# A change to a kernel

A Trainium2 kernel in raw Bass. Each change is traced through the code before it is run; then its result is given, and at the end why.

## The inputs

From the reference program:

~~~python
kernel_name = 'mk_sandwich_d1_jaxref_r8_e0248d'
_drawn_inputs = setup_inputs
def setup_inputs(seed: int=0):
    np.random.seed(seed)
    _w = jnp.asarray
    def _L0_attn_setup():
        import jax, jax.numpy as jnp
        import numpy as np
        B, T, C = (4, 512, 128)
        key = jax.random.key(seed)
        ks = jax.random.split(key, 6)
        s = 1.0 / np.sqrt(C)
        x = jax.random.normal(ks[0], (B, T, C), dtype=jnp.float32)
        Wi = jax.random.uniform(ks[1], (C, C), jnp.float32, -s, s)
        bi = jax.random.uniform(ks[2], (C,), jnp.float32, -s, s)
        Wr = jax.random.uniform(ks[3], (C, C), jnp.float32, -s, s)
        br = jax.random.uniform(ks[4], (C,), jnp.float32, -s, s)
        cap_lambda = jax.random.uniform(ks[5], (1,), jnp.float32, 0.9, 0.999)
        return {'x': x, 'Wi': Wi, 'bi': bi, 'Wr': Wr, 'br': br, 'cap_lambda': cap_lambda}
    _L0_attn_in = _L0_attn_setup()
    def _L0_ffn_setup():
        import jax, jax.numpy as jnp
        import numpy as np
        E = 32
        K = 4
        H = 128
        I = 96
        ROUTED_SCALING_FACTOR = 1.0
        key = jax.random.key(seed)
        k0, k1, k2, k3, k4, k5 = jax.random.split(key, 6)
        return {'hidden_states': jax.random.normal(k0, (1, 256, H), jnp.float32), 'gate_w': jax.random.normal(k1, (E, H), jnp.float32) * 0.02, 'w1': jax.random.normal(k2, (E, H, I), jnp.float32) * 0.02, 'w3': jax.random.normal(k3, (E, H, I), jnp.float32) * 0.02, 'w2': jax.random.normal(k4, (E, I, H), jnp.float32) * 0.02, 'e_bias': jax.random.normal(k5, (E,), jnp.float32) * 0.02}
    _L0_ffn_in = _L0_ffn_setup()
    _d = {'L0_attn_x': _L0_attn_in['x'], 'L0_attn_Wi': _L0_attn_in['Wi'], 'L0_attn_bi': _L0_attn_in['bi'], 'L0_attn_Wr': _L0_attn_in['Wr'], 'L0_attn_br': _L0_attn_in['br'], 'L0_attn_cap_lambda': _L0_attn_in['cap_lambda'], 'L0_ffn_gate_w': _L0_ffn_in['gate_w'], 'L0_ffn_w1': _L0_ffn_in['w1'], 'L0_ffn_w3': _L0_ffn_in['w3'], 'L0_ffn_w2': _L0_ffn_in['w2'], 'L0_ffn_e_bias': _L0_ffn_in['e_bias']}
    _x0 = _d['L0_attn_x']
    _d['L0_attn_x'] = jax.random.normal(jax.random.fold_in(jax.random.key(seed), 1), (16, 256, 128), dtype=_x0.dtype)
    del _x0
    return _d
def setup_inputs(seed=0):
    import zlib
    import numpy as np
    out = dict(_drawn_inputs(seed))
    spreads = {}
    factors = {'L0_attn_br': 4.451}
    for name, (base, spread) in spreads.items():
        noise = np.random.default_rng([zlib.crc32(name.encode()), seed]).standard_normal(out[name].shape)
        drawn = base * np.exp(spread * noise) if base else spread * noise
        out[name] = jnp.asarray(drawn.astype(out[name].dtype))
    for name, factor in factors.items():
        out[name] = (out[name] * factor).astype(out[name].dtype)
    return out
~~~

## The kernel

This version passes the check below. Parts that the changes do not touch are left out, as marked.

~~~python
from contextlib import ExitStack
import concourse.bass as bass
# ... lines 3 to 9 stand in the diff
U32 = mybir.dt.uint32
I32 = mybir.dt.int32
P = 128
EPS = 1e-5
K = 4
GT = 4
HALVES = 2
SLOTS = 4
DVE_TABLES = 26
def sandwich_kernel(nc: bass.Bass, x, Wi, bi, Wr, br, cap, gate_w, w1, w3, w2, e_bias, out, xs, ys):
    B, T, C = x.shape
    E, _, I = w1.shape
    TILES = B * T // P
    G = TILES // GT
    GH = G // HALVES
# ... lines 25 to 28 left out
    MAX_BLOCKS = ys[0].shape[0] // P
# ... lines 30 to 32 left out
    with ExitStack() as ctx:
        def sb(name, shape, dt=F32):
            return ctx.enter_context(nc.sbuf_tensor(name, shape, dt))
        def sem(name):
            return ctx.enter_context(nc.semaphore(name))
        bank = [ctx.enter_context(nc.psum_tensor(f"bank{i}", [P, 512], F32)) for i in range(8)]
        ps_xnT, ps_zi, ps_zr, ps_h, ps_x2T, ps_logit, ps_pos = bank[:7]
        ps_setup = bank[7]
        ps_xbT, ps_gu, ps_aT, ps_y = (bank[2 * i:2 * i + 2] for i in range(4))
        wi_raw, wr_raw, gate_raw = sb("wi_raw", [P, C]), sb("wr_raw", [P, C]), sb("gate_raw", [E, C])
# ... lines 43 to 50 stand in the diff
        ebias = sb("ebias", [P, E])
        ident = sb("ident", [P, P])
        before = sb("before", [P, P], BF16)
        ones = sb("ones", [P, P], BF16)
# ... lines 55 to 88 left out
        xb = sb("xb", [P, SLOTS, C])
        xbT_h, xbT_l = sb("xbT_h", [C, 2, 2, P], F16), sb("xbT_l", [C, 2, 2, P], F16)
        act_t, silu2, act_a = (sb(n, [P, 2, 2, I]) for n in ("act_t", "silu2", "act_a"))
        act_h, act_l = sb("act_h", [P, 2, 2, I], F16), sb("act_l", [P, 2, 2, I], F16)
        aT, yb = sb("aT", [I, 2, 2, 2, P], F16), sb("yb", [P, 2, 2, C])
        yk = [sb(f"yk{h}", [P, TH, K, C]) for h in range(HALVES)]
        w13_raw = yk[1][:].rearrange("p t k c -> p (t k c)")[:, 0:E * 2 * I].rearrange("p (e w i) -> p e w i", e=E, w=2)
# ... lines 96 to 102 stand in the diff
        v_var1, a_std1, v_rstd1, v_shift1, a_xn, pe_xnT, a_xnT, pe_z, a_t, a_at, a_at2, a_gate = (sem(n) for n in (
            "v_var1", "a_std1", "v_rstd1", "v_shift1", "a_xn", "pe_xnT", "a_xnT", "pe_z", "a_t", "a_at", "a_at2", "a_gate"))
        v_gated, v_gx, v_scan, pe_h = (sem(n) for n in ("v_gated", "v_gx", "v_scan", "pe_h"))
        v_sth, v_varh, a_stdh, v_rstdh, v_shifth, a_hn, v_x1, v_st2, v_var2, a_std2, v_st1 = (sem(n) for n in (
            "v_sth", "v_varh", "a_stdh", "v_rstdh", "v_shifth", "a_hn", "v_x1", "v_st2", "v_var2", "a_std2", "v_st1"))
        v_rstd2, v_shift2, a_xn2, pe_x2T, a_x2T, a_x2c, pe_logit, a_th = (sem(n) for n in (
            "v_rstd2", "v_shift2", "a_xn2", "pe_x2T", "a_x2T", "a_x2c", "pe_logit", "a_th"))
        v_biased, v_top, v_top_i, v_top_f, v_hot, v_mask, v_add4, v_seen = (sem(n) for n in (
            "v_biased", "v_top", "v_top_i", "v_top_f", "v_hot", "v_mask", "v_add4", "v_seen"))
        v_chosen, v_wsel, v_wscore, v_wsum, v_winv, v_wt = (sem(n) for n in (
            "v_chosen", "v_wsel", "v_wscore", "v_wsum", "v_winv", "v_wt"))
        pe_pos, v_pos, v_picked, v_rowf, v_row = (sem(n) for n in ("pe_pos", "v_pos", "v_picked", "v_rowf", "v_row"))
        l_act, l_tab, l_mix = (sem(n) for n in ("l_act", "l_tab", "l_mix"))
        s_scat = [sem(f"s_scat{h}") for h in range(HALVES)]
        v_pack = sem("v_pack")
        pe_cnt, v_tcol, pe_tab, v_tab = sem("pe_cnt"), sem("v_tcol"), sem("pe_tab"), sem("v_tab")
        s_fill = [sem(f"s_fill{h}") for h in range(HALVES)]
        s_tail = [sem(f"s_tail{h}") for h in range(HALVES)]
        s_xb = [[sem(f"s_xb{h}_{u}") for u in range(SLOTS)] for h in range(HALVES)]
        s_ys = [[sem(f"s_ys{h}_{p}") for p in range(2)] for h in range(HALVES)]
        b_xT, b_xh, b_xl, b_gu, b_tanh, b_silu, b_act, b_ah, b_al, b_aT, b_aTc, b_y, b_yc = (
            [sem(f"{n}{h}") for h in range(HALVES)] for n in (
                "b_xT", "b_xh", "b_xl", "b_gu", "b_tanh", "b_silu", "b_act", "b_ah", "b_al", "b_aT", "b_aTc", "b_y", "b_yc"))
        v_wmax, pe_wmax, v_wrow, pe_wrow, v_wscale, a_wh, v_wl = (sem(n) for n in (
            "v_wmax", "pe_wmax", "v_wrow", "pe_wrow", "v_wscale", "a_wh", "v_wl"))
        s_yk = [sem(f"s_yk{g}") for g in range(G)]
        c_ve, c_std, c_rstd, s_fin, c_fin = (sem(n) for n in ("c_ve", "c_std", "c_rstd", "s_fin", "c_fin"))
        s_out = sem("s_out")
# ... lines 131 to 138 left out
        def steps_value(eng, h):
            eng.wait_ge(v_tab, h + 1)
            return eng.value_load(steps_of[h][0:1, 0:1], min_val=TH * K // SLOTS - 3, max_val=MAX_BLOCKS // SLOTS - 3)
        def rows_loader(eng, name, n):
            regs = [eng.alloc_register(f"{name}{i}") for i in range(n)]
            def load(table, at, top):
                eng.load(regs, table[0:1, bass.ds(at, n)])
# ... lines 146 to 149 left out
        def zero_tails(eng, load_four, h):
            eng.wait_ge(v_tab, h + 1)
            with eng.Fori(0, E // 4) as e:
                for r in load_four(tail_of[h], e * 4, E * REGION - P):
                    eng.dma_start(xs[h][bass.ds(r, P), :], zeros[:]).then_inc(s_tail[h], 16)
        block = ctx.enter_context(nc.Block())
        @block.sync
        def _(sp):
            sp.dma_start(x_sb[:, 0:GT, :], x_rows[:, 0:GT, :]).then_inc(s_x, 16)
            sp.dma_start(wi_raw[:], Wi).then_inc(s_wmix, 16)
            sp.dma_start(wr_raw[:], Wr).then_inc(s_wmix, 16)
            sp.dma_start(gate_raw[:], gate_w).then_inc(s_wmix, 16)
            with nc.allow_non_contiguous_dma(reason="one bias per channel"):
                sp.dma_start(bias_i[:], bi.rearrange("(p a) -> p a", a=1)).then_inc(s_small, 16)
                sp.dma_start(bias_r[:], br.rearrange("(p a) -> p a", a=1)).then_inc(s_small, 16)
                sp.dma_start(decay[:, 0:1], cap.rearrange("(a b) -> a b", a=1).to_broadcast([P, 1])).then_inc(s_small, 16)
                sp.dma_start(ebias[:], e_bias.rearrange("(a b) -> a b", a=1).to_broadcast([P, E])).then_inc(s_small, 16)
            for g in range(1, G):
                sp.wait_ge(s_x, 16 * g)
                sp.dma_start(x_sb[:, g * GT:(g + 1) * GT, :], x_rows[:, g * GT:(g + 1) * GT, :]).then_inc(s_x, 16)
            sp.wait_ge(s_const, 2)
            for h in range(HALVES):
                sp.dma_start(xs[h][E * REGION:E * REGION + SLOTS * P, :].rearrange("(n p) c -> p n c", p=P),
                             zeros[:].unsqueeze(1).to_broadcast([P, SLOTS, C])).then_inc(s_fill[h], 16)
                sp.dma_start(ys[h].rearrange("(n p) c -> p n c", p=P)[:, TH * K:, :],
                             zeros[:].unsqueeze(1).to_broadcast([P, MAX_BLOCKS - TH * K, C])).then_inc(s_fill[h], 16)
            four = rows_loader(sp, "row", SLOTS)
            def blocks(h, most_before):
                sp.wait_ge(s_fill[h], 32)
                sp.wait_ge(s_tail[h], 16 * E)
                sp.wait_ge(s_scat[h], 16 * TH * K)
                most = steps_value(sp, h)
# ... lines 182 to 211 stand in the diff
            for h in range(HALVES):
                most_before = blocks(h, most_before)
            for h in range(HALVES):
                for g in range(h * GH, h * GH + GH):
                    sp.wait_ge(c_fin, g + 1)
                    sp.dma_start(out_rows[:, g * GT:(g + 1) * GT, :], x_sb[:, g * GT:(g + 1) * GT, :]).then_inc(s_out, 16)
            sp.wait_ge(s_out, 16 * G)
        @block.gpsimd
        def _(pool):
            pool.memset(zeros[:], 0.0).then_inc(s_const, 1)
            pool.memset(ident[:], 0.0).then_inc(s_z0, 1)
# ... lines 223 to 228 left out
            pool.memset(wmax[:], 0.0)
# ... lines 230 to 233 left out
            pool.affine_select(out=ident[:], in_=ident[:], compare_op=ALU.not_equal, fill=1.0, base=0,
# ... lines 235 to 237 left out
            for h in range(HALVES):
                for g in range(h * GH, h * GH + GH):
                    pool.wait_ge(v_row, g + 1)
                    pool.wait_ge(a_x2c, g + 1)
                    for j in range(GT):
                        for k in range(K):
                            pool.indirect_dma_start(
                                out=xs[h], out_offset=bass.IndirectOffsetOnAxis(
                                    ap=row_xs[:, (g * GT + j) * K + k:(g * GT + j) * K + k + 1], axis=0),
                                in_=xn2_all[:, g * GT + j, :],
                                in_offset=None).then_inc(s_scat[h], 16)
                if h:
                    zero_tails(pool, rows_loader(pool, "tail", 4), h)
            for h in range(HALVES):
# ... lines 252 to 258 stand in the diff
                        for k in range(K):
                            pool.indirect_dma_start(
                                out=yk[h][:, g * GT + j - h * TH, k, :], out_offset=None, in_=ys[h],
                                in_offset=bass.IndirectOffsetOnAxis(ap=row_ys[:, (g * GT + j) * K + k:(g * GT + j) * K + k + 1], axis=0),
                            ).then_inc(s_yk[g], 16)
        @block.scalar
# ... lines 265 to 273 stand in the diff
            act.wait_ge(l_act, 2)
            act.activation(decay[:, 3:4], decay[:, 2:3], ACT.Ln, bias=1.0).then_inc(s_decay, 1)
            act.mul(bias_i[:], bias_i[:], 0.5)
            act.mul(bias_r[:], bias_r[:], 0.5).then_inc(s_bias, 1)
# ... lines 278 to 280 left out
            def norm(out, source, rstd, shift):
                for j in range(GT):
                    ins = act.activation(out[:, j, :], source(j), ACT.Identity, bias=shift[:, j:j + 1], scale=rstd[:, j:j + 1])
                return ins
            def norm_first(g):
                act.wait_ge(v_shift1, g + 1)
                ge(act, pe_xnT, g)
                norm(xn, lambda j: x_sb[:, bass.ds(g * GT + j, 1), :].rearrange("p a c -> p (a c)"),
                     rstd1, shift1).then_inc(a_xn, 1)
            def copy_first(g):
# ... lines 291 to 293 left out
                act.copy(xnT[:], ps_xnT[:]).then_inc(a_xnT, 1)
            def gates(g):
                act.wait_ge(pe_z, g + 1)
                act.activation(ti[:], ps_zi[:], ACT.Tanh, bias=bias_i[:], scale=0.5)
                act.activation(tr[:], ps_zr[:], ACT.Tanh, bias=bias_r[:], scale=0.5).then_inc(a_t, 1)
                act.wait_ge(a_t, g + 1)
                ge(act, v_scan, g)
                act.activation(at[:], tr[:], ACT.Exp, bias=decay[:, 5:6], scale=decay[:, 5:6]).then_inc(a_at, 1)
# ... lines 302 to 306 left out
            def root(g):
                act.wait_ge(a_at2, g + 1)
                act.activation(bq[:], at2[:], ACT.Sqrt, bias=decay[:, 4:5], scale=-0.25).then_inc(a_gate, 1)
# ... lines 310 to 318 left out
            def norm_second(g):
# ... lines 320 to 322 left out
                norm(xn2, lambda j: x_sb[:, bass.ds(g * GT + j, 1), :].rearrange("p a c -> p (a c)"),
                     rstd2, shift2).then_inc(a_xn2, 1)
            def copy_second(g):
                act.wait_ge(pe_x2T, g + 1)
                ge(act, pe_logit, g)
                act.copy(xn2T[:], ps_x2T[:]).then_inc(a_x2T, 1)
            def keep_second(g):
                act.wait_ge(a_xn2, g + 1)
                act.copy(xn2_all[:, bass.ds(g * GT, GT), :], xn2[:]).then_inc(a_x2c, 1)
            def scores(g):
                act.wait_ge(pe_logit, g + 1)
                ge(act, v_chosen, g)
                act.activation(th[:].rearrange("p j e -> p (j e)"), ps_logit[:, 0:GT * E], ACT.Tanh,
                               scale=0.5).then_inc(a_th, 1)
            def step(s, mix, nxt, old, sec, rt):
                if rt:
                    scores(s - 3)
                if mix:
                    gates(s)
                if nxt:
                    std_first(s + 1)
                if mix:
                    root(s)
                if old:
                    std_mixed(s - 1)
                if sec:
                    std_second(s - 2)
                    norm_second(s - 2)
                if old:
                    norm_mixed(s - 1)
                if nxt:
                    norm_first(s + 1)
                if sec:
                    copy_second(s - 2)
                if nxt:
                    copy_first(s + 1)
                if sec:
                    keep_second(s - 2)
            std_first(0)
            norm_first(0)
# ... lines 363 to 375 stand in the diff
                    wait_apart(act, b_y[h - 1], most_before * 2 + 6)
                most_before = most
# ... lines 378 to 383 stand in the diff
                            act.wait_ge(b_y[h], t - 5)
                        act.copy(aT[:, p, :, :, :].rearrange("i b f t -> i (b f t)"),
                                 ps_aT[p][0:I, :].bitcast(F16)[:, 0:4 * P]).then_inc(b_aTc[h], 1)
# ... lines 387 to 395 stand in the diff
                            "t (b w i) -> t b w i", b=2, w=2)[:, :, 0, :], ACT.Tanh, scale=wscale[:, 2:3]).then_inc(b_tanh[h], 1)
                for t in range(6):
                    slot(t, t % 2, stages(t))
# ... lines 399 to 405 stand in the diff
                act.activation(std3[:, g % 2, :], mv3[:, g % 2, :, 1], ACT.Sqrt, bias=eps_c[:]).then_inc(c_std, 1)
        @block.vector
        def _(dve):
            def bn(source, st):
# ... lines 410 to 416 left out
            def x_tile(g):
                return lambda j: x_sb[:, bass.ds(g * GT + j, 1), :].rearrange("p a c -> p (a c)")
            def stats_first(g):
                wait_apart(dve, s_x, 16 * (g + 1))
# ... lines 421 to 428 left out
            def shift(g, v_rstd, r, mv, out, v_shift):
                dve.wait_ge(v_rstd, g + 1)
                dve.scalar_tensor_tensor(out=out[:], in0=mv[:, :, 0], scalar=-1.0, in1=r[:],
                                         op0=ALU.mult, op1=ALU.mult).then_inc(v_shift, 1)
            def recur(g):
                dve.wait_ge(a_gate, g + 1)
                dve.scalar_tensor_tensor(out=gated[:], in0=ti[:], scalar=1.0, in1=xnT[:],
                                         op0=ALU.add, op1=ALU.mult).then_inc(v_gated, 1)
                dve.wait_ge(v_gated, g + 1)
                dve.tensor_tensor(gx[:], bq[:], gated[:], ALU.mult).then_inc(v_gx, 1)
            def scan(g):
                dve.wait_ge(v_gx, g + 1)
                ge(dve, pe_h, g)
                for t in range(0, GC, SEQ):
                    ins = dve.tensor_tensor_scan(hT[:, t:t + SEQ], at[:, t:t + SEQ], gx[:, t:t + SEQ], 0.0,
                                                 ALU.mult, ALU.add)
                ins.then_inc(v_scan, 1)
            def add_mixed(g):
                dve.wait_ge(a_hn, g + 1)
                dve.tensor_tensor(x_sb[:, bass.ds(g * GT, GT), :], x_sb[:, bass.ds(g * GT, GT), :], hn[:],
                                  ALU.add).then_inc(v_x1, 1)
            def choose(g):
                dve.wait_ge(a_th, g + 1)
                dve.scalar_tensor_tensor(out=biased[:], in0=th[:], scalar=0.5,
                                         in1=ebias_half[:].unsqueeze(1).to_broadcast([P, GT, E]),
                                         op0=ALU.mult, op1=ALU.add).then_inc(v_biased, 1)
# ... lines 455 to 464 left out
            def one_hot(g):
                dve.wait_ge(v_top_f, g + 1)
                dve.tensor_tensor(hot_all[:, bass.ds(g * GT, GT), :, :],
                                  iota_e[:].unsqueeze(1).unsqueeze(1).to_broadcast([P, GT, K, E]),
                                  top_f[:].unsqueeze(3).to_broadcast([P, GT, K, E]), ALU.is_equal).then_inc(v_hot, 1)
            def masks(g):
                wait_apart(dve, v_hot, g + 1)
                ge(dve, pe_pos, g)
                with nc.allow_low_precision(reason="a mask of zeros and ones"):
                    dve.tensor_reduce(mask[:], hot_all[:, bass.ds(g * GT, GT), :, :].rearrange("p j k e -> p j e k"),
                                      AX_X, ALU.add).then_inc(v_mask, 1)
            def weights_chosen(g):
                dve.tensor_tensor(chosen[:], hot_all[:, bass.ds(g * GT, GT), :, :],
                                  th[:].unsqueeze(2).to_broadcast([P, GT, K, E]), ALU.mult).then_inc(v_chosen, 1)
            def count(g, reset=0):
                dve.wait_ge(v_mask, g + 1)
                dve.tensor_reduce(add4[:], mask[:].rearrange("p j e -> p e j"), AX_X, ALU.add).then_inc(v_add4, 1)
                dve.wait_ge(v_chosen, g + 1)
                dve.tensor_reduce(wsel[:], chosen[:], AX_X, ALU.add).then_inc(v_wsel, 1)
# ... lines 484 to 487 left out
                with nc.allow_low_precision(reason="counts of at most 16"):
                    dve.tensor_tensor(seen[:], seen[:], add4[:], ALU.add).then_inc(v_seen, 1)
            def rows(g):
                dve.wait_ge(v_pos, g + 1)
                dve.tensor_tensor(picked[:], hot_all[:, bass.ds(g * GT, GT), :, :],
                                  pos[:].unsqueeze(2).to_broadcast([P, GT, K, E]), ALU.mult).then_inc(v_picked, 1)
                dve.wait_ge(v_wsel, g + 1)
                dve.tensor_scalar(wscore[:], wsel[:], 0.5, 0.5, ALU.mult, ALU.add).then_inc(v_wscore, 1)
                wait_apart(dve, v_picked, g + 1)
                group = row_f[:, bass.ds(g * GT, GT), :]
                dve.tensor_reduce(group, picked[:], AX_X, ALU.add).then_inc(v_rowf, 1)
                dve.wait_ge(v_wscore, g + 1)
                dve.tensor_reduce(wsum[:], wscore[:], AX_X, ALU.add).then_inc(v_wsum, 1)
                dve.wait_ge(v_rowf, g + 1)
                dve.tensor_copy(row_xs[:, bass.ds(g * GT * K, GT * K)].rearrange("p (j k) -> p j k", j=GT),
# ... lines 503 to 509 stand in the diff
                if nxt:
                    stats_first(s + 1)
                if old:
                    wait_apart(dve, v_sth, s)
                    aggregate(sth, mvh).then_inc(v_varh, 1)
                if rt:
                    choose(s - 3)
                if nxt:
                    var_first(s + 1)
                if rt:
# ... lines 520 to 522 left out
                    dve.tensor_copy(top_f[:], top_i[:, :, 0:K]).then_inc(v_top_f, 1)
                if rt:
                    one_hot(s - 3)
                    masks(s - 3)
# ... lines 527 to 532 stand in the diff
                    dve.wait_ge(v_winv, s - 2)
                    dve.tensor_tensor(wt_all[:, bass.ds((s - 3) * GT, GT), :], wscore[:],
                                      winv[:].unsqueeze(2).to_broadcast([P, GT, K]), ALU.mult).then_inc(v_wt, 1)
                if old:
                    rstd(s - 1, a_stdh, rstdh, stdh, v_rstdh)
                if sec:
                    shift(s - 2, v_rstd2, rstd2, mv2, shift2, v_shift2)
                if nxt:
                    rstd(s + 1, a_std1, rstd1, std1, v_rstd1)
                if old:
                    shift(s - 1, v_rstdh, rstdh, mvh, shifth, v_shifth)
                if nxt:
                    shift(s + 1, v_rstd1, rstd1, mv1, shift1, v_shift1)
                if mix:
                    recur(s)
                if mix:
                    scan(s)
                if old:
# ... lines 551 to 555 left out
            def tables(h):
                n = [h * DVE_TABLES + 1]
                def link(ins):
                    n[0] += 1
                    ins.then_inc(l_tab, 1)
                    dve.wait_ge(l_tab, n[0])
                dve.wait_ge(pe_cnt, h + 1)
                link(dve.tensor_copy(cnt[:], ps_pos[:, 128:128 + E]))
# ... lines 564 to 566 left out
                link(dve.tensor_scalar(cnt_up[:], cnt[:], float(P - 1), None, ALU.add))
                link(dve.tensor_scalar(nblk_i[:], cnt_up[:], 7, None, ALU.logical_shift_right))
                link(dve.tensor_copy(nblk[:], nblk_i[:]))
                link(dve.tensor_tensor_scan(cum[:], ones_e[:], nblk[:], 0.0, ALU.mult, ALU.add))
                link(dve.tensor_scalar(past[:], cum[:], iota_p[:], None, ALU.is_le))
                link(dve.tensor_tensor(past_n[:], past[:], nblk[:], ALU.mult))
                link(dve.tensor_reduce(tcol[:, 0:1], past[:], AX_X, ALU.add))
                link(dve.tensor_reduce(tcol[:, 1:2], past_n[:], AX_X, ALU.add))
                link(dve.tensor_scalar(tcol[:, 2:3], tcol[:, 0:1], float(E - 1), None, ALU.min))
                link(dve.tensor_tensor(tcol[:, 3:4], iota_p[:], tcol[:, 1:2], ALU.subtract))
                link(dve.tensor_scalar(tcol[:, 4:5], tcol[:, 3:4], float(P), None, ALU.mult))
                link(dve.scalar_tensor_tensor(out=tcol[:, 5:6], in0=tcol[:, 0:1], scalar=float(REGION), in1=tcol[:, 4:5],
                                              op0=ALU.mult, op1=ALU.add))
                dve.tensor_tensor(past_n[:], cnt[:], region_e[:], ALU.add).then_inc(v_tcol, 1)
                link(dve.tensor_scalar(steps_u[:, 0:1], cum[0:1, E - 1:E], -1.0 - 2.0 * SLOTS, None, ALU.add))
                link(dve.tensor_scalar(steps_of[h][:], steps_u[:, 0:1], SLOTS.bit_length() - 1, None, ALU.logical_shift_right))
# ... lines 583 to 585 left out
                link(dve.tensor_copy(expert_of[h][:], ps_setup[0:1, 0:P]))
                dve.tensor_copy(row_of[h][:], ps_setup[0:1, P:2 * P]).then_inc(v_tab, 1)
                link(dve.tensor_tensor(past[:], cum[:], nblk[:], ALU.subtract))
                link(dve.scalar_tensor_tensor(out=pack[:], in0=past[:], scalar=float(P), in1=region_e[:],
                                              op0=ALU.mult, op1=ALU.subtract))
                for g in range(h * GH, (h + 1) * GH):
                    link(dve.tensor_tensor(picked[:], hot_all[:, g * GT:(g + 1) * GT, :, :],
                                           pack[:].unsqueeze(1).unsqueeze(1).to_broadcast([P, GT, K, E]), ALU.mult))
                    link(dve.tensor_reduce(wsel[:], picked[:], AX_X, ALU.add))
# ... lines 595 to 604 stand in the diff
                def link(ins):
                    n[0] += 1
# ... lines 607 to 614 stand in the diff
                link(dve.tensor_copy(wrow[:, 2:3], wpow[:, 0:1]))
                link(dve.tensor_tensor(wrow[:, 6:7], wrow[:, 4:5], wrow[:, 4:5], ALU.mult))
# ... lines 617 to 630 stand in the diff
            dve.memset(decay[:, 4:5], 0.25)
            dve.wait_ge(s_decay, 1)
            dve.scalar_tensor_tensor(out=decay[:, 5:6], in0=decay[:, 0:1], scalar=0.0, in1=decay[:, 3:4],
                                     op0=ALU.max, op1=ALU.add).then_inc(l_tab, 1)
            dve.wait_ge(l_tab, 1)
            dve.tensor_scalar(decay[:, 5:6], decay[:, 5:6], -4.0, None, ALU.mult).then_inc(s_decay, 1)
            dve.wait_ge(s_setT, 1)
            dve.tensor_copy(wiT[:], ps_setup[:, 0:P])
            dve.tensor_copy(wrT[:], ps_setup[:, P:2 * P])
            dve.tensor_copy(gateT[:], ps_setup[:, 2 * P:2 * P + E]).then_inc(s_wT, 1)
            dve.wait_ge(s_const, 2)
            dve.tensor_copy(ident_h[:], ident[:]).then_inc(s_wT, 1)
            dve.tensor_scalar(ebias_half[:], ebias[:], 0.5, None, ALU.add).then_inc(v_ebias, 1)
            dve.wait_ge(v_ebias, 1)
# ... lines 645 to 661 stand in the diff
                    for p in range(2):
                        wait_apart(dve, s_ys[0][p], most_before * 16 + 48)
                most_before = most
                def slot(t, q, p, on):
                    gu = ps_gu[p][:, 0:4 * I].rearrange("t (b w i) -> t b w i", b=2, w=2)
                    if on[2]:
# ... lines 668 to 689 stand in the diff
                    for p in range(2):
                        slot(q * 2 + 4 + p, q, p, stages())
                for t in range(4):
                    slot(most * 2 + 6 + t, most + 1 + t // 2, t % 2, stages(left=t))
            def combine(g, h):
                b = g % 2
                n = [g * (K + 1)]
                def link(ins):
                    n[0] += 1
                    ins.then_inc(l_mix, 1)
                    wait_apart(dve, l_mix, n[0])
# ... lines 701 to 703 left out
                for k in range(K):
                    for j in range(GT):
                        t = g * GT + j
                        y = yk[h][:, t - h * TH, k, :]
                        if k == 0:
                            ins = dve.tensor_scalar(mix[:, b, j, :], y, wt_all[:, t, 0:1], None, ALU.mult)
                        else:
                            ins = dve.scalar_tensor_tensor(out=mix[:, b, j, :], in0=y, scalar=wt_all[:, t, k:k + 1],
                                                           in1=mix[:, b, j, :], op0=ALU.mult, op1=ALU.add)
                    link(ins)
                link(bn(lambda j: mix[:, b, j, :], st3))
                aggregate(st3, mv3[:, b, :, :]).then_inc(c_ve, 1)
                assert n[0] == (g + 1) * (K + 1)
            def finish(g):
# ... lines 718 to 721 left out
                for j in range(GT):
                    dve.tensor_scalar(mix[:, b, j, :], mix[:, b, j, :], mv3[:, b, j, 0:1], rstd3[:, b, j:j + 1],
                                      ALU.subtract, ALU.mult).then_inc(s_fin, 1)
                dve.wait_ge(s_fin, GT * (g + 1))
                dve.tensor_tensor(x_sb[:, g * GT:(g + 1) * GT, :], mix[:, b, :, :], x_sb[:, g * GT:(g + 1) * GT, :],
                                  ALU.add).then_inc(c_fin, 1)
            dve.tensor_scalar(wt_all[:], wt_all[:], wscale[:, 3:4], None, ALU.mult).then_inc(v_wt, 1)
            dve.wait_ge(v_wt, G + 1)
            for g in range(G):
# ... lines 731 to 733 left out
            finish(G - 1)
        @block.tensor
        def _(pe):
            pe.wait_ge(s_const, 2)
            pe.wait_ge(s_wmix, 48)
            pe.transpose(ps_setup[:, 0:P], wi_raw[:], ident[:])
            pe.transpose(ps_setup[:, P:2 * P], wr_raw[:], ident[:])
            pe.transpose(ps_setup[:, 2 * P:2 * P + E], gate_raw[:], ident[0:E, 0:E]).then_inc(s_setT, 1)
            def turn_first(g):
                pe.wait_ge(a_xn, g + 1)
                ge(pe, a_xnT, g)
                for j in range(GT):
                    ins = pe.transpose(ps_xnT[:, j * P:(j + 1) * P], xn[:, j, :], ident[:])
# ... lines 747 to 751 left out
            def mixed(g):
                pe.wait_ge(v_scan, g + 1)
                ge(pe, a_hn, g)
                for j in range(GT):
                    ins = pe.transpose(ps_h[:, j * P:(j + 1) * P], hT[:, j * P:(j + 1) * P], ident[:])
                ins.then_inc(pe_h, 1)
            def turn_second(g):
                pe.wait_ge(a_xn2, g + 1)
                ge(pe, a_x2T, g)
                for j in range(GT):
                    ins = pe.transpose(ps_x2T[:, j * P:(j + 1) * P], xn2[:, j, :], ident[:])
# ... lines 763 to 780 left out
            def tables(h):
# ... lines 782 to 784 left out
                pe.transpose(ps_setup[0:1, 0:P], tcol[:, 2:3], ident[:])
                pe.transpose(ps_setup[0:1, P:2 * P], tcol[:, 5:6], ident[:]).then_inc(pe_tab, 1)
            def step(s, mix, nxt, sec, rt, reset=0):
                if rt:
                    positions(s - 3, reset)
                if sec:
                    turn_second(s - 2)
                if nxt:
                    turn_first(s + 1)
                if mix:
                    mixed(s)
                if sec:
                    router(s - 2)
                if nxt:
                    mixer(s + 1)
            turn_first(0)
            pe.wait_ge(s_wT, 2)
            mixer(0)
# ... lines 803 to 812 stand in the diff
            tables(0)
# ... lines 814 to 820 stand in the diff
                if h:
                    wait_apart(pe, b_yc[h - 1], most_before * 2 + 6)
                most_before = most
                def slot(t, q, p, on, e_gu, e_y):
                    o = 1 - p
                    if on[0]:
                        for b in range(2):
                            pe.wait_ge(s_xb[h][2 * p + b], q * 16 + 48)
                            ins = pe.transpose(ps_xbT[p][:, b * P:(b + 1) * P], xb[:, 2 * p + b, :], ident[:])
                        ins.then_inc(b_xT[h], 1)
                    if on[1]:
                        pe.wait_ge(b_xl[h], t)
                        if on[3]:
                            pe.wait_ge(b_act[h], t - 2)
                        for b in range(2):
                            dst = ps_gu[o][:, b * 2 * I:(b + 1) * 2 * I]
                            w_h, w_l = (w[:, bass.ds(e_gu[b], 1), :, :].rearrange("c a w i -> c (a w i)")
                                        for w in (w13_h, w13_l))
# ... lines 839 to 842 left out
                    if on[4]:
                        pe.wait_ge(b_aTc[h], t - 3)
                        if on[6]:
                            pe.wait_ge(b_yc[h], t - 5)
                        for b in range(2):
                            dst = ps_y[p][:, b * P:(b + 1) * P]
                            w_h, w_l = (w[:, bass.ds(e_y[b], 1), :].rearrange("i a c -> i (a c)") for w in (w2_h, w2_l))
# ... lines 850 to 853 left out
                    if on[3]:
                        pe.wait_ge(b_al[h], t - 2)
                        aT16 = ps_aT[o][0:I, :].bitcast(F16)
                        for b in range(2):
                            for f, part in enumerate((act_h, act_l)):
                                at16 = (2 * b + f) * P
                                ins = pe.transpose(aT16[:, at16:at16 + P], part[:, o, b, :], ident_h[:])
                        ins.then_inc(b_aT[h], 1)
                def step(t, q, on0, on1):
                    e_y = back_experts(expert_of[h], q * SLOTS, E - 1) if on1[4] else [None] * 4
                    at = 0 if isinstance(q, int) and q == -2 else q * SLOTS + 6
                    e_gu = gu_experts(expert_of[h], at, E - 1)
                    if isinstance(q, int) and q == -2:
                        e_gu = [None] * 2 + e_gu[0:2]
                    slot(t, q, 0, on0, e_gu[0:2], e_y[0:2])
                    slot(t + 1, q, 1, on1, e_gu[2:4], e_y[2:4])
                for t in (0, 2, 4):
                    step(t, t // 2 - 2, stages(t), stages(t + 1))
                with pe.Fori(1, most + 1) as q:
                    step(q * 2 + 4, q, stages(), stages())
                for t in (0, 2):
                    step(most * 2 + 6 + t, most + 1 + t // 2, stages(left=t), stages(left=t + 1))
_INS = ["L0_attn_x", "L0_attn_Wi", "L0_attn_bi", "L0_attn_Wr", "L0_attn_br", "L0_attn_cap_lambda",
        "L0_ffn_gate_w", "L0_ffn_w1", "L0_ffn_w3", "L0_ffn_w2", "L0_ffn_e_bias"]
def kernel(**inputs):
# ... lines 879 to 884 left out
    for name in _INS:
        a = _np.ascontiguousarray(inputs[name])
        arrays[f"in_{name}_dram"] = a
        args.append(nc.dram_tensor(f"in_{name}_dram", a.shape, _mybir.dt.from_np(a.dtype), kind="ExternalInput").ap())
    shape = inputs["L0_attn_x"].shape
    experts = inputs["L0_ffn_gate_w"].shape[0]
    fp32 = _mybir.dt.float32
    args.append(nc.dram_tensor("out_0_dram", shape, fp32, kind="ExternalOutput").ap())
    tokens = shape[0] * shape[1] // HALVES
    blocks = -(-(tokens * K // P + experts - 1) // SLOTS) * SLOTS
    for kind, rows in (("xs", (experts + 1) * (tokens + P)), ("ys", blocks * P)):
# ... lines 896 to 899 left out
~~~

## The check

Each version is built for the chip and then run in the instruction-level simulator with its race detector on. The run must end, and the outputs must be finite and agree with the reference within bounds. A version can fail by a data race, a semaphore race, a deadlock, NaN or inf, wrong values, a read of memory that it has not written, or a refusal by the build. The simulator fills memory that was never written with NaN and refuses most reads of bytes that still belong to an earlier tile.

## Change 1, to the kernel above

~~~diff
--- before.py
+++ after.py
@@ -3,7 +3,7 @@
 from concourse import mybir
 ALU = mybir.AluOpType
 ACT = mybir.ActivationFunctionType
-AX_X = mybir.AxisListType.X
+AX_X, AX_XY = mybir.AxisListType.X, mybir.AxisListType.XY
 F32 = mybir.dt.float32
 BF16 = mybir.dt.bfloat16
 F16 = mybir.dt.float16
@@ -43,8 +43,8 @@
         wiT, wrT, gateT = sb("wiT", [C, P]), sb("wrT", [C, P]), sb("gateT", [C, E])
         w13_h, w13_l = sb("w13_h", [C, E, 2, I], F16), sb("w13_l", [C, E, 2, I], F16)
         w2_h, w2_l = sb("w2_h", [I, E, C], F16), sb("w2_l", [I, E, C], F16)
-        wmax, wtop = sb("wmax", [P, 2]), sb("wtop", [1, 2])
-        wpow, wrow, wscale = sb("wpow", [1, 2]), sb("wrow", [1, 8]), sb("wscale", [P, 8])
+        wmax, wtop3 = sb("wmax", [P, 3]), sb("wtop3", [1, 3])
+        wtop, wpow, wrow, wscale = sb("wtop", [1, 2]), sb("wpow", [1, 2]), sb("wrow", [1, 8]), sb("wscale", [P, 8])
         ones_row = sb("ones_row", [1, P])
         ident_h = sb("ident_h", [P, P], F16)
         bias_i, bias_r, decay = sb("bias_i", [P, 1]), sb("bias_r", [P, 1]), sb("decay", [P, 6])
@@ -96,7 +96,8 @@
         w2_raw = yk[0][:].rearrange("p t k c -> p (t k c)")[0:I, 0:E * C].rearrange("p (e c) -> p e c", e=E)
         mix = sb("mix", [P, 2, GT, C])
         st3, mv3, std3, rstd3 = sb("st3", [P, GT, 6]), sb("mv3", [P, 2, GT, 2]), sb("std3", [P, 2, GT]), sb("rstd3", [P, 2, GT])
-        s_wmix, s_wexp, s_small, s_x = sem("s_wmix"), sem("s_wexp"), sem("s_small"), sem("s_x")
+        s_wmix, s_small, s_x = sem("s_wmix"), sem("s_small"), sem("s_x")
+        s_wexp = [sem(f"s_wexp{i}") for i in (1, 3, 2)]
         v_ebias = sem("v_ebias")
         s_const, s_z0, s_setT, s_wT, s_bias, s_decay = (sem(n) for n in (
             "s_const", "s_z0", "s_setT", "s_wT", "s_bias", "s_decay"))
@@ -182,30 +183,19 @@
                 top = (E + 1) * REGION - P
                 def load(r, u):
                     sp.dma_start(xb[:, u, :], xs[h][bass.ds(r, P), :]).then_inc(s_xb[h][u], 16)
-                def store(q, p):
-                    sp.wait_ge(b_yc[h], q * 2 + p + 1)
-                    sp.dma_start(ys[h][bass.ds((q * SLOTS + 2 * p) * P, 2 * P), :].rearrange("(b p) c -> p b c", p=P),
-                                 yb[:, p, :, :]).then_inc(s_ys[h][p], 16)
-                def step(q, stored):
+                def step(q):
                     rows = four(row_of[h], q * SLOTS + SLOTS, top)
                     for p in range(2):
                         sp.wait_ge(b_xT[h], q * 2 + p + 1)
                         for u in (2 * p, 2 * p + 1):
                             load(rows[u], u)
-                        if stored is not None:
-                            store(stored, p)
                 rows = four(row_of[h], 0, top)
                 if h:
                     wait_apart(sp, b_xT[h - 1], most_before * 2 + 6)
                 for u in range(SLOTS):
                     load(rows[u], u)
-                step(0, None)
-                step(1, None)
-                with sp.Fori(0, most) as q:
-                    step(q + 2, q)
-                for q in range(3):
-                    for p in range(2):
-                        store(most + q, p)
+                with sp.Fori(0, most + 2) as q:
+                    step(q)
                 return most
             zero_tails(sp, four, 0)
             most_before = None
@@ -252,7 +242,7 @@
                 steps = steps_value(pool, h)
                 for p in range(2):
                     wait_apart(pool, s_ys[h][p], steps * 16 + 48)
-                pool.wait_ge(v_wl, 1)
+                pool.wait_ge(v_wl, 4)
                 pool.wait_ge(v_pack, (h + 1) * GH)
                 for g in range(h * GH, h * GH + GH):
                     for j in range(GT):
@@ -265,9 +255,9 @@
         def _(act):
             act.wait_ge(s_small, 64)
             act.wait_ge(s_wmix, 48)
-            act.dma_start(w13_raw[:, :, 0, :], w1.rearrange("e h i -> h e i")).then_inc(s_wexp, 16)
-            act.dma_start(w13_raw[:, :, 1, :], w3.rearrange("e h i -> h e i")).then_inc(s_wexp, 16)
-            act.dma_start(w2_raw, w2.rearrange("e i h -> i e h")).then_inc(s_wexp, 16)
+            act.dma_start(w13_raw[:, :, 0, :], w1.rearrange("e h i -> h e i")).then_inc(s_wexp[0], 16)
+            act.dma_start(w13_raw[:, :, 1, :], w3.rearrange("e h i -> h e i")).then_inc(s_wexp[1], 16)
+            act.dma_start(w2_raw, w2.rearrange("e i h -> i e h")).then_inc(s_wexp[2], 16)
             act.activation(decay[:, 1:2], decay[:, 0:1], ACT.Abs).then_inc(l_act, 1)
             act.wait_ge(l_act, 1)
             act.activation(decay[:, 2:3], decay[:, 1:2], ACT.Exp, scale=-1.0).then_inc(l_act, 1)
@@ -363,13 +353,14 @@
             copy_first(0)
             for s in range(4):
                 step(s, True, True, s >= 1, s >= 2, s >= 3)
-            act.wait_ge(v_wscale, 1)
-            act.activation(w13_h[:], w13_raw, ACT.Identity, scale=wscale[:, 0:1]).then_inc(a_wh, 1)
-            act.activation(w2_h[:], w2_raw, ACT.Identity, scale=wscale[0:I, 1:2]).then_inc(a_wh, 1)
             with act.Fori(4, G - 1) as s:
                 step(s, True, True, True, True, True)
+            act.wait_ge(v_wscale, 1)
             for s in range(G - 1, G + 3):
                 step(s, s < G, False, s <= G, s <= G + 1, True)
+                e = slice((s - G + 1) * E // 4, (s - G + 2) * E // 4)
+                act.activation(w13_h[:, e, :, :], w13_raw[:, e, :, :], ACT.Identity, scale=wscale[:, 0:1])
+                act.activation(w2_h[:, e, :], w2_raw[:, e, :], ACT.Identity, scale=wscale[0:I, 1:2]).then_inc(a_wh, 1)
             for h in range(HALVES):
                 most = steps_value(act, h)
                 if h:
@@ -378,6 +369,10 @@
                 act.preload_act_table(ACT.Tanh)
                 def slot(t, p, on):
                     o = 1 - p
+                    if on[5]:
+                        act.wait_ge(b_yc[h], t - 4)
+                        act.dma_start(ys[h][bass.ds((t - 5) * (2 * P), 2 * P), :].rearrange("(b p) c -> p b c", p=P),
+                                      yb[:, o, :, :]).then_inc(s_ys[h][o], 16)
                     if on[4]:
                         act.wait_ge(b_aT[h], t - 3)
                         if on[6]:
@@ -387,9 +382,6 @@
                     if on[0]:
                         act.wait_ge(b_xT[h], t + 1)
                         act.copy(xbT_h[:, p, :, :].rearrange("c b t -> c (b t)"), ps_xbT[p][:, 0:2 * P]).then_inc(b_xh[h], 1)
-                    if on[2]:
-                        act.wait_ge(b_act[h], t - 1)
-                        act.copy(act_h[:, p, :, :], act_a[:, p, :, :]).then_inc(b_ah[h], 1)
                     if on[1]:
                         act.wait_ge(b_gu[h], t)
                         act.activation(act_t[:, o, :, :], ps_gu[o][:, 0:4 * I].rearrange(
@@ -399,7 +391,7 @@
                 with act.Fori(1, most + 1) as q:
                     for p in range(2):
                         slot(q * 2 + 4 + p, p, stages())
-                for t in range(4):
+                for t in range(5):
                     slot(most * 2 + 6 + t, t % 2, stages(left=t))
             for g in range(G):
                 act.wait_ge(c_ve, g + 1)
@@ -503,7 +495,7 @@
                                 group).then_inc(v_row, 1)
                 dve.wait_ge(v_wsum, g + 1)
                 dve.reciprocal(winv[:], wsum[:]).then_inc(v_winv, 1)
-            def step(s, mix, nxt, old, sec, rt):
+            def step(s, mix, nxt, old, sec, rt, between=None):
                 if old:
                     wait_apart(dve, pe_h, s)
                     bn(lambda j: ps_h[:, j * P:(j + 1) * P], sth).then_inc(v_sth, 1)
@@ -527,6 +519,8 @@
                     weights_chosen(s - 3)
                     count(s - 3)
                     rows(s - 3)
+                if between:
+                    between()
                 if sec:
                     rstd(s - 2, a_std2, rstd2, std2, v_rstd2)
                 if rt:
@@ -595,10 +589,10 @@
                     dve.tensor_tensor(row_ys[:, g * GT * K:(g + 1) * GT * K].rearrange("p (j k) -> p j k", j=GT),
                                       row_f[:, g * GT:(g + 1) * GT, :], wsel[:], ALU.add).then_inc(v_pack, 1)
                 assert n[0] == (h + 1) * DVE_TABLES + 1
-            def weights_max():
-                dve.wait_ge(s_wexp, 48)
-                dve.tensor_reduce(wmax[:, 0:1], w13_raw.rearrange("c e w i -> c (e w i)"), AX_X, ALU.max, apply_absolute_value=True)
-                dve.tensor_reduce(wmax[0:I, 1:2], w2_raw.rearrange("i e c -> i (e c)"), AX_X, ALU.max,
+            def weights_max(part):
+                dve.wait_ge(s_wexp[part], 16)
+                raw = w13_raw[:, :, part, :] if part < 2 else w2_raw
+                dve.tensor_reduce(wmax[0:raw.shape[0], part:part + 1], raw, AX_XY, ALU.max,
                                   apply_absolute_value=True).then_inc(v_wmax, 1)
             def weights_scale():
                 n = [0]
@@ -607,8 +601,9 @@
                     ins.then_inc(v_wrow, 1)
                     dve.wait_ge(v_wrow, n[0])
                 dve.wait_ge(pe_wmax, 1)
-                link(dve.tensor_reduce(wtop[:], ps_setup[0:1, 0:2 * P].rearrange("a (w p) -> a w p", w=2), AX_X, ALU.max))
-                link(dve.tensor_scalar(wtop[:], wtop[:], 2.0 ** -60, None, ALU.max))
+                link(dve.tensor_reduce(wtop3[:], ps_setup[0:1, 0:3 * P].rearrange("a (w p) -> a w p", w=3), AX_X, ALU.max))
+                link(dve.tensor_scalar(wtop[:], wtop3[:, 1:3], 2.0 ** -60, None, ALU.max))
+                link(dve.tensor_tensor(wtop[:, 0:1], wtop[:, 0:1], wtop3[:, 0:1], ALU.max))
                 link(dve.tensor_scalar(wpow[:].bitcast(U32), wtop[:].bitcast(U32), 0x7F800000, None, ALU.bitwise_and))
                 link(dve.tensor_scalar(wrow[:, 4:6], wpow[:], 2.0, None, ALU.mult))
                 link(dve.reciprocal(wrow[:, 0:2], wrow[:, 4:6]))
@@ -617,14 +612,13 @@
                 link(dve.tensor_tensor(wrow[:, 3:4], wrow[:, 6:7], wpow[:, 1:2], ALU.mult))
                 dve.wait_ge(pe_wrow, 1)
                 dve.tensor_copy(wscale[:, 0:4], ps_setup[:, 0:4]).then_inc(v_wscale, 1)
-            def weights_rest():
-                dve.wait_ge(v_wscale, 1)
-                for part, (lo, hi, raw) in enumerate(((w13_l[:], w13_h[:], w13_raw), (w2_l[:], w2_h[:], w2_raw))):
-                    dve.wait_ge(a_wh, part + 1)
-                    rows = raw.shape[0]
-                    ins = dve.scalar_tensor_tensor(out=lo, in0=raw, scalar=wscale[0:rows, part:part + 1], in1=hi,
-                                                   op0=ALU.mult, op1=ALU.subtract)
-                ins.then_inc(v_wl, 1)
+            def weights_rest(quarter):
+                dve.wait_ge(a_wh, quarter + 1)
+                e = slice(quarter * E // 4, (quarter + 1) * E // 4)
+                dve.scalar_tensor_tensor(out=w13_l[:, e, :, :], in0=w13_raw[:, e, :, :], scalar=wscale[:, 0:1],
+                                         in1=w13_h[:, e, :, :], op0=ALU.mult, op1=ALU.subtract)
+                dve.scalar_tensor_tensor(out=w2_l[:, e, :], in0=w2_raw[:, e, :], scalar=wscale[0:I, 1:2],
+                                         in1=w2_h[:, e, :], op0=ALU.mult, op1=ALU.subtract).then_inc(v_wl, 1)
             stats_first(0)
             var_first(0)
             dve.wait_ge(s_small, 64)
@@ -645,17 +639,16 @@
             rstd(0, a_std1, rstd1, std1, v_rstd1)
             shift(0, v_rstd1, rstd1, mv1, shift1, v_shift1)
             for s in range(4):
-                step(s, True, True, s >= 1, s >= 2, s >= 3)
-                if s == 2:
-                    weights_max()
-            weights_scale()
+                step(s, True, True, s >= 1, s >= 2, s >= 3,
+                     between=[None, lambda: weights_max(0), lambda: (weights_max(1), weights_max(2)), weights_scale][s])
             with dve.Fori(4, GH + 3) as s:
                 step(s, True, True, True, True, True)
-            weights_rest()
             tables(0)
             for s in range(GH + 3, G + 3):
-                step(s, s < G, s + 1 < G, s <= G, s <= G + 1, True)
+                step(s, s < G, s + 1 < G, s <= G, s <= G + 1, True,
+                     between=(lambda: weights_rest(s - G)) if s >= G else None)
             tables(1)
+            weights_rest(3)
             for h in range(HALVES):
                 most = steps_value(dve, h)
                 if h:
@@ -668,22 +661,27 @@
                         dve.wait_ge(b_tanh[h], t - 1)
                         dve.scalar_tensor_tensor(out=silu2[:, p, :, :], in0=act_t[:, p, :, :], scalar=1.0,
                                                  in1=gu[:, :, 0, :], op0=ALU.add, op1=ALU.mult).then_inc(b_silu[h], 1)
-                        dve.wait_ge(b_silu[h], t - 1)
-                        if on[4]:
-                            dve.wait_ge(b_al[h], t - 3)
-                        dve.tensor_tensor(act_a[:, p, :, :], silu2[:, p, :, :], gu[:, :, 1, :], ALU.mult).then_inc(b_act[h], 1)
                     if on[0]:
                         dve.wait_ge(b_xh[h], t + 1)
                         dve.tensor_tensor(xbT_l[:, p, :, :].rearrange("c b t -> c (b t)"), ps_xbT[p][:, 0:2 * P],
                                           xbT_h[:, p, :, :].rearrange("c b t -> c (b t)"), ALU.subtract).then_inc(b_xl[h], 1)
                     if on[2]:
-                        dve.wait_ge(b_ah[h], t - 1)
-                        dve.tensor_tensor(act_l[:, p, :, :], act_a[:, p, :, :], act_h[:, p, :, :], ALU.subtract).then_inc(b_al[h], 1)
+                        dve.wait_ge(b_silu[h], t - 1)
+                        if on[4]:
+                            dve.wait_ge(b_al[h], t - 3)
+                        dve.tensor_tensor(act_a[:, p, :, :], silu2[:, p, :, :], gu[:, :, 1, :], ALU.mult).then_inc(b_act[h], 1)
                     if on[4]:
                         dve.wait_ge(b_y[h], t - 3)
                         if on[6]:
                             dve.wait_ge(s_ys[h][p], q * 16)
                         dve.tensor_copy(yb[:, p, :, :].rearrange("t b c -> t (b c)"), ps_y[p][:, 0:2 * P]).then_inc(b_yc[h], 1)
+                    if on[2]:
+                        dve.wait_ge(b_act[h], t - 1)
+                        if on[4]:
+                            dve.wait_ge(b_aT[h], t - 3)
+                        dve.tensor_copy(act_h[:, p, :, :], act_a[:, p, :, :]).then_inc(b_ah[h], 1)
+                        dve.wait_ge(b_ah[h], t - 1)
+                        dve.tensor_tensor(act_l[:, p, :, :], act_a[:, p, :, :], act_h[:, p, :, :], ALU.subtract).then_inc(b_al[h], 1)
                 for t in range(6):
                     slot(t, t // 2 - 2, t % 2, stages(t))
                 with dve.Fori(1, most + 1) as q:
@@ -803,10 +801,11 @@
             for s in range(4):
                 step(s, True, True, s >= 2, s >= 3)
                 if s == 2:
-                    pe.wait_ge(v_wmax, 1)
-                    pe.transpose(ps_setup[0:1, 0:P], wmax[:, 0:1], ident[:])
-                    pe.transpose(ps_setup[0:1, P:2 * P], wmax[:, 1:2], ident[:]).then_inc(pe_wmax, 1)
-            pe.wait_ge(v_wrow, 8)
+                    pe.wait_ge(v_wmax, 3)
+                    for part in range(3):
+                        ins = pe.transpose(ps_setup[0:1, part * P:(part + 1) * P], wmax[:, part:part + 1], ident[:])
+                    ins.then_inc(pe_wmax, 1)
+            pe.wait_ge(v_wrow, 9)
             pe.matmul(ps_setup[:, 0:4], ones_row[:], wrow[:, 0:4], start=True, stop=True).then_inc(pe_wrow, 1)
             with pe.Fori(4, GH + 3) as s:
                 step(s, True, True, True, True)
@@ -814,7 +813,7 @@
             for s in range(GH + 3, G + 3):
                 step(s, s < G, s + 1 < G, s < G + 2, True, 1)
             tables(1)
-            pe.wait_ge(v_wl, 1)
+            pe.wait_ge(v_wl, 4)
             back_experts, gu_experts = rows_loader(pe, "expert_y", 4), rows_loader(pe, "expert_gu", 4)
             for h in range(HALVES):
                 most = steps_value(pe, h)
~~~

### Trace

1. The diff, hunk by hunk.
- `AX_XY` is added.
- `wmax` grows to [P,3]; `wtop3` [1,3] is new.
- `s_wexp` becomes three semaphores.
- sync: `store` is removed; the load loop is `Fori(0, most + 2)`.
- gpsimd: `v_wl` 4 in place of 1 before the gathers.
- scalar: one semaphore per weight DMA. The `w13_h`/`w2_h` casts move into steps G-1 to G+2 by quarters. Stores to `ys` are issued here. The `act_h` copy leaves. The tail runs 5 slots.
- vector: `step` takes `between`. `weights_max(part)` is split, `weights_scale` gains a link, `weights_rest(quarter)` is split, and their calls move inside steps, except `weights_rest(3)`, which follows `tables(1)`. The slot is reordered and gains the `act_h` copy.
- tensor: three `wmax` transposes to `ps_setup`, `v_wrow` 9, `v_wl` 4.

2. Weight DMAs and maxima. Does each `weights_max(part)` read landed data? Parts 0 and 1 are `w13_raw[:, :, part, :]`, filled by the w1 and w3 DMAs on `s_wexp[0]` and `s_wexp[1]`; part 2 is `w2_raw` on `s_wexp[2]`. Each wait is for 16, the full increment of a single DMA. The operand is [128, 32, 96] or [96, 32, 128], and reducing X and Y leaves one value per partition, matching the [rows, 1] output. Both are in SBUF. Rows 96 to 127 of column 2 are covered by `pool.memset(wmax[:], 0.0)`, and vector passes `s_const` 2 before its steps; whether that semaphore covers the memset depends on lines left out.

3. The scale chain. `wtop3` holds w1, w3, w2. `wtop[:]` takes `wtop3[:, 1:3]` floored at 2^-60, giving (w3, w2); then column 0 is maxed with w1. Links: reduce, floor, max, and, times 2, reciprocal, copy to 2:3, square to 6:7, product to 3:4. That is 9, equal to `pe.wait_ge(v_wrow, 9)`. Three transposes fill columns 0 to 383 of a 512-column bank. The earlier readers of that bank finished at `s_wT` 2, which tensor awaited. Values and counts agree.

4. Placement of the maxima. The list `[None, lambda: weights_max(0), lambda: (weights_max(1), weights_max(2)), weights_scale][s]` runs part 0 in step 1 and parts 1 and 2 in step 2. After its own step 2, tensor awaits `v_wmax` 3, supplied in vector's step 2 by instructions that depend only on the DMAs. Then it raises `pe_wmax`. Could tensor fail to leave step 2? `mixed(2)` needs `v_scan` 3, from `scan(2)` in vector step 2. `turn_second(0)` needs `a_xn2` 1, which needs `shift(0, ...)` raising `v_shift2` in vector step 2. All of these lie before vector's step 3, so `pe_wmax` does arrive.

5. Placement of `weights_scale`: it is the `between` of vector step 3. Inside `step`, `if between: between()` stands after `rows(s - 3)` and before `if sec: rstd(s - 2, ...)`, `shift(s - 2, ...)`, `recur(s)` and `scan(s)`. The function ends with `dve.wait_ge(pe_wrow, 1)` and the copy into `wscale`. Who raises `pe_wrow`, and when? Tensor's code is:
`for s in range(4): step(s, ...)`, with the transposes under `if s == 2`, then outside the loop `pe.wait_ge(v_wrow, 9)` and the matmul `.then_inc(pe_wrow, 1)`. So tensor must issue its whole step 3 before that matmul.

6. Tensor's step 3 by hand, arguments (3, True, True, True, True).
- `positions(0, ...)` is in lines left out; nothing rests on it.
- `turn_second(1)` does `pe.wait_ge(a_xn2, 2)`. The second increment of `a_xn2` is scalar's `norm_second(1)`, in scalar step 3. It takes `shift2` from vector's `shift(s - 2, v_rstd2, ...)` with s = 3, issued after `between()`. Scalar's wait on it is in lines left out.
- `mixed(3)` does `pe.wait_ge(v_scan, 4)`. This one is fully printed. `v_scan` is incremented once per `scan(g)`, by `ins.then_inc(v_scan, 1)`. Vector has run `scan(0)`, `scan(1)`, `scan(2)`, so the value is 3. `scan(3)` is in vector's step 3, after `between()`.

7. Is there an escape? Vector's instruction stream is taken in order, so `scan(3)` cannot pass `dve.wait_ge(pe_wrow, 1)`. Tensor's sequencer likewise cannot reach the matmul past `pe.wait_ge(v_scan, 4)`. The Trainium skill's PSUM page allows only weight loads to be pulled ahead on tensor and has matmuls start in program order. `pe_wrow` has no other increment in the printed code: only that matmul raises it. The cycle is vector at `pe_wrow` 1, tensor at `v_scan` 4 inside step 3, and `scan(3)` behind vector's wait. It holds for every timing. In the version before, `weights_scale()` stood after the four vector steps, so `scan(3)` had been issued before vector waited and tensor could leave step 3.

8. Remaining places. The lambdas are called within their own iteration, so `s - G` takes 0, 1, 2, and `weights_rest(3)` follows `tables(1)`. Scalar raises `a_wh` after steps G-1 to G+2, that is 1 to 4. Vector's step G asks for `a_wh` 1, after scalar's step G-1, whose needs come from vector's earlier steps. `v_wl` reaches 4, which gpsimd and tensor await. The `Fori` bound `most + 2` has q up to most+1, so `b_xT` up to 2*most+4 of the 2*most+6 made.

9. The slot. The store in slot t awaits `b_yc` t-4, i.e. block pair t-5 (counted from 0) copied, and reads `yb[:, o]` with the parity of t-5. The `act_h` overwrite awaits `b_aT` t-3, the transposes of the previous pair with that parity. `yb` is rewritten only after `s_ys[h][p]` reaches `q * 16`. For t = 7, q = 1, p = 1, the pair is t-4 = 3, so pair 1 must be stored: one store, 16. That agrees. The contents of `stages` are left out, but this region lies long after step 3.

10. Build side. New operands are SBUF or PSUM read by vector, with at most one PSUM input; `wmax` and `wtop3` add a few bytes; two semaphores are added. Nothing printed is refused.

11. Weighing. One certain fault stands: the circular wait in step 3 among `pe_wrow`, `v_scan` and vector's program order. It is met before any expert matmul and on every schedule, with no race shown earlier. The forecast is a deadlock.

Verdict before the run: it deadlocks (chance of passing: 3 in 100).

### Result

The version deadlocked.

~~~text
DeadlockException: Deadlock detected!
simulate(): machine quiescent with 15 timeline(s) still parked — deadlock:
  Core 0: DVE waits for PE, PE waits for ACT, ACT waits for DVE.
  The program has branches, so an instruction said to be still to come may never run.
  Core 0: DVE is stuck at I-2202 (TensorCopy, kernel.py:614): pe_wrow (Sem222) is 0 and must be >= 1. PE I-3666 (Matmult, kernel.py:809) would add 1, but comes 22 instructions af
~~~

## Trying a fix

Steps 5 to 7 found it: vector's TensorCopy at line 614 awaits `pe_wrow` (0, needs 1) from PE's Matmult at line 809, still 22 instructions off where the message is cut. This repair lets `scan(3)` issue first; only the wait and copy move, leaving the scale chain inside step 3.

~~~diff
--- before.py
+++ after.py
@@ -611,4 +611,5 @@
                 link(dve.tensor_tensor(wrow[:, 6:7], wrow[:, 4:5], wrow[:, 4:5], ALU.mult))
                 link(dve.tensor_tensor(wrow[:, 3:4], wrow[:, 6:7], wpow[:, 1:2], ALU.mult))
+            def weights_spread():
                 dve.wait_ge(pe_wrow, 1)
                 dve.tensor_copy(wscale[:, 0:4], ps_setup[:, 0:4]).then_inc(v_wscale, 1)
@@ -642,4 +643,5 @@
                 step(s, True, True, s >= 1, s >= 2, s >= 3,
                      between=[None, lambda: weights_max(0), lambda: (weights_max(1), weights_max(2)), weights_scale][s])
+            weights_spread()
             with dve.Fori(4, GH + 3) as s:
                 step(s, True, True, True, True, True)
~~~

With the wait after step 3, `scan(3)` raises `v_scan` to 4, tensor leaves its step 3, finds `v_wrow` at 9 and issues the matmul. No count changes, and `v_wscale` still arrives before scalar needs it. Vector's later reads of `wscale` are ordered through `v_wscale` and `a_wh`. The remaining risk is in the reordered slot and the scalar stores, which the deadlock hid; their five-slot tail rests on the left-out `stages`. The printed counts agree. Chance of passing: 87 in 100.

The patched version passed the check.

The run confirms that the fault is gone and that the reordered slot and scalar stores, which the deadlock had hidden, pass in the simulator; the patched version was not run on a chip. The patch cures the fault: `v_wscale` is still raised, only later, and the scale chain stays in step 3. It gives up the copy into `wscale` inside that step. Tensor's matmul could likely move between `positions(0, ...)` and `turn_second(1)` instead.

## Why change 1 failed

The rule is that one engine's wait holds back everything behind it in its stream; the code and the message decide the case. In the kernel before the change, `weights_scale()` stood after vector's four steps, so `shift(1, ...)` and `scan(3)` were both issued before vector waited.

A chip should hang too, because the printed waits on `pe_wrow` and `v_scan` alone close a cycle there; not run.

The trace in hindsight. The forecast of a deadlock was right. Steps 5 to 7 decided it.

Step 7 is false in one detail: "tensor at `v_scan` 4 inside step 3". `step` calls `turn_second` before `mixed`, so `a_xn2` 2 is likely the earlier stop, and the message has PE waiting for ACT. `v_scan` is 3 there and would block tensor as well, but further on. Step 6 had listed the right wait and declined to rest on it, because scalar's wait is left out.

The recounts hold: nine links, `b_xT` up to 2*most+4, and for slot 7 one store, 16. The patched version's pass shows no second fault, and settles step 2's doubt about the `wmax` memset and step 9's about `stages`, for the simulator.

To carry over. When a cross-engine wait moves earlier in an engine's stream, find where the other engine issues the increment, and list every wait ahead of it that needs, directly or through a third engine, something the first engine issues after the moved wait.
